# A change to a kernel

A Trainium2 kernel in raw Bass. Each change is traced through the code before it is run; then its result is given, and at the end why.

## The inputs

From the reference program:

~~~python
kernel_name = 'mk_recurrent_d1_jaxref_r8_b58ba0'
_drawn_inputs = setup_inputs
def setup_inputs(seed: int=0):
    np.random.seed(seed)
    _w = jnp.asarray
    def _L0_attn_setup():
        import jax, jax.numpy as jnp
        import numpy as np
        EMBED_DIM = 256
        NUM_HEADS = 32
        HEAD_DIM = EMBED_DIM // NUM_HEADS
        BATCH = 2
        SEQ_LEN = 256
        key = jax.random.key(seed)
        ks = jax.random.split(key, 5)
        scale = 1.0 / np.sqrt(EMBED_DIM)
        x = jax.random.normal(ks[0], (BATCH, SEQ_LEN, EMBED_DIM), dtype=jnp.float32)
        Wq = jax.random.normal(ks[1], (EMBED_DIM, EMBED_DIM), dtype=jnp.float32) * scale
        Wk = jax.random.normal(ks[2], (EMBED_DIM, EMBED_DIM), dtype=jnp.float32) * scale
        Wv = jax.random.normal(ks[3], (EMBED_DIM, EMBED_DIM), dtype=jnp.float32) * scale
        Wo = jax.random.normal(ks[4], (EMBED_DIM, EMBED_DIM), dtype=jnp.float32) * scale
        return {'x': x, 'Wq': Wq, 'Wk': Wk, 'Wv': Wv, 'Wo': Wo}
    _L0_attn_in = _L0_attn_setup()
    def _L0_ffn_setup():
        import jax, jax.numpy as jnp
        import numpy as np
        N_GROUP = 8
        TOPK_GROUP = 3
        TOP_K = 6
        ROUTED_SCALE = 1.0
        key = jax.random.key(seed)
        ks = jax.random.split(key, 8)
        B, S, H, I, E = (2, 256, 256, 128, 32)
        SI = 2 * I
        s = 0.02
        return {'hidden_states': jax.random.normal(ks[0], (B, S, H), jnp.float32), 'gate_weight': jax.random.normal(ks[1], (E, H), jnp.float32) * s, 'w1': jax.random.normal(ks[2], (E, I, H), jnp.float32) * s, 'w2': jax.random.normal(ks[3], (E, H, I), jnp.float32) * s, 'w3': jax.random.normal(ks[4], (E, I, H), jnp.float32) * s, 'sw1': jax.random.normal(ks[5], (SI, H), jnp.float32) * s, 'sw2': jax.random.normal(ks[6], (H, SI), jnp.float32) * s, 'sw3': jax.random.normal(ks[7], (SI, H), jnp.float32) * s}
    _L0_ffn_in = _L0_ffn_setup()
    _d = {'L0_attn_x': _L0_attn_in['x'], 'L0_attn_Wq': _L0_attn_in['Wq'], 'L0_attn_Wk': _L0_attn_in['Wk'], 'L0_attn_Wv': _L0_attn_in['Wv'], 'L0_attn_Wo': _L0_attn_in['Wo'], 'L0_ffn_gate_weight': _L0_ffn_in['gate_weight'], 'L0_ffn_w1': _L0_ffn_in['w1'], 'L0_ffn_w2': _L0_ffn_in['w2'], 'L0_ffn_w3': _L0_ffn_in['w3'], 'L0_ffn_sw1': _L0_ffn_in['sw1'], 'L0_ffn_sw2': _L0_ffn_in['sw2'], 'L0_ffn_sw3': _L0_ffn_in['sw3']}
    _x0 = _d['L0_attn_x']
    _d['L0_attn_x'] = jax.random.normal(jax.random.fold_in(jax.random.key(seed), 1), (8, 512, 256), dtype=_x0.dtype)
    del _x0
    return _d
def setup_inputs(seed=0):
    import zlib
    import numpy as np
    out = dict(_drawn_inputs(seed))
    spreads = {}
    factors = {'L0_attn_Wq': 7.196,
     'L0_attn_Wk': 7.267,
     'L0_attn_Wv': 7.167,
     'L0_attn_Wo': 7.189,
     'L0_ffn_gate_weight': 8.0,
     'L0_ffn_w1': 8.0,
     'L0_ffn_w2': 8.0,
     'L0_ffn_w3': 8.0,
     'L0_ffn_sw1': 7.606,
     'L0_ffn_sw2': 7.551,
     'L0_ffn_sw3': 7.53}
    for name, (base, spread) in spreads.items():
        noise = np.random.default_rng([zlib.crc32(name.encode()), seed]).standard_normal(out[name].shape)
        drawn = base * np.exp(spread * noise) if base else spread * noise
        out[name] = jnp.asarray(drawn.astype(out[name].dtype))
    for name, factor in factors.items():
        out[name] = (out[name] * factor).astype(out[name].dtype)
    return out
~~~

## The kernel

This version passes the check below. Parts that the changes do not touch are left out, as marked.

~~~python
from contextlib import ExitStack
import numpy as np
import concourse.bass as bass
from concourse import mybir
ALU = mybir.AluOpType
ACT = mybir.ActivationFunctionType
F32 = mybir.dt.float32
BF16 = mybir.dt.bfloat16
F16 = mybir.dt.float16
I32 = mybir.dt.int32
I16 = mybir.dt.int16
AX_X = mybir.AxisListType.X
P = 128
B, S, H = 8, 512, 256
T = B * S
TILES = T // P
TB = S // P
HC = H // P
E, I, SI = 32, 128, 256
GROUPS, TOP_GROUPS, TOP_K = 8, 3, 6
PER_GROUP = E // GROUPS
HEAD_DIM = 8
SCALE = 1.0 / float(np.sqrt(HEAD_DIM))
EPS = 1e-5
XN_RING = 2
BATCH_ROWS = TB * TOP_K
WEXP = HC * 2 * I + H
PART = 256
EB = E // B
HALF = EB // 2
X_UP, W_UP = 256.0, 64.0
PARTS = ((0, 0), (0, 1), (1, 0))
SHARED = ((0, 0), (1, 0), (0, 1))
SLOT_TILES = T * TOP_K // P + E
PAIRS, DEEP = SLOT_TILES // 2, 6
RING = 2 * DEEP
FIELDS, FIELD = 6, 5
WORDS = -(-SLOT_TILES // FIELDS)
GATHERS = TILES * TOP_K
GATHER_PAIRS = GATHERS // 2
GATH_RING = 16
BEHIND = 4 * DEEP + 2
SLOTS = SLOT_TILES * P
FIRST_PAGES = tuple(-(-((t + 1) * TOP_K + E - 1) // 4) * 4 for t in range(TB))
WARM = 28
def registers(nc, engine, table, at, n, most):
    return nc.values_load_multi_w_load_instructions(
        table[0:1, bass.ds(at, n)], engines=[engine], min_val=0, max_val=most,
        skip_runtime_bounds_check_because="the tables' entries are bounded where they are computed")[1]
def in_steps(*stages):
    for s in range(min(-lead for _, lead, _ in stages), max(n - lead for _, lead, n in stages)):
        for stage, lead, n in stages:
            if 0 <= s + lead < n:
                stage(s + lead)
def gated_attention_moe(nc, x, wq, wk_, wvT, wo, gwT, wexp, sw13T, sw2T, out):
    with ExitStack() as ctx:
        def sb(name, shape, dt=F32):
            return ctx.enter_context(nc.sbuf_tensor(name, shape, dt))
        def sem(name):
            return ctx.enter_context(nc.semaphore(name))
        def sems(name, n):
            return [sem(f"{name}{i}") for i in range(n)]
        slots_d = nc.dram_tensor("slots_d", [SLOTS, H], F32).ap()
        slots16_d = slots_d.bitcast(F16)
        ysh_d = nc.dram_tensor("ysh_d", [T, H], F32).ap()
        table_d = nc.dram_tensor("table_d", [2 * WORDS], I16).ap()
# ... lines 67 to 72 left out
        def carve(n, dt=F32):
            places["at"] += n
            v = early[:, places["at"] - n:places["at"]]
            return v if dt == F32 else v.bitcast(dt)
        def chunks(v, c=HC):
            return v.rearrange("p (c n) -> p c n", c=c)
        split_0 = carve(TB * H)
        xn = [chunks(carve(TB * H), TB) for _ in range(XN_RING)][::-1]
        xnT = [chunks(carve(HC * S)) for _ in range(2)]
        w_q, w_k, w_vT, w_o, sw2 = (chunks(carve(HC * H)) for _ in range(5))
        raw_at = (XN_RING * TB * H, 2 * HC * S + (1 + XN_RING) * TB * H + 5 * HC * H)
        raw_last = [early[:, at:at + HALF * WEXP].rearrange("p (e c) -> p e c", e=HALF) for at in raw_at]
        sw13_raw = w_all[:, (E - 2) * WEXP:(E - 2) * WEXP + 2 * HC * SI]
        sw13 = sb("sw13", [P, 2, 2, HC, SI], F16)
        xnT16 = sb("xnT16", [P, 2, HC, S], F16)
        g_w = sb("g_w", [P, HC, E])
        pad = sb("pad", [P, H])
        ident = sb("ident", [P, P])
        tri = sb("tri", [P, P], BF16)
        ones = sb("ones", [P, P], BF16)
        work = sb("work", [P, 9 * 512 + 1024])
        def part(at, n, c=None):
            return chunks(work[:, at:at + n], c) if c else work[:, at:at + n]
        g_s, a_s, p_s = (part(512 * k, 512, HC) for k in range(3))
        r_s, m_s = a_s, p_s
        silu_s = [part(1536 + 512 * k, 512) for k in range(2)]
        hT_s = part(2560, 1024, HC)
        y_s = part(3584, 1024, TB)
        split = [v.rearrange("p (t c) -> p t c", t=TB) for v in (split_0, part(4608, 1024))]
        split16 = [v.bitcast(F16).rearrange("p (t s c) -> p t s c", t=TB, s=2) for v in (split_0, part(4608, 1024))]
        mx, nmx, rsum, rinv = (sb(n, [P, HC]) for n in ("mx", "nmx", "rsum", "rinv"))
        xT = part(0, RING * H).bitcast(F16).rearrange("p (k c n) -> p k c n", k=DEEP, c=2 * HC)
        at = RING * H
        silu_e, h_e = ([part(at + (2 * n + k) * 2 * I, 2 * I, 2) for k in range(2)] for n in range(2))
        at += 8 * I
        hT_e = [part(at + 2 * P * k, 2 * P).bitcast(F16).rearrange("p (s h n) -> p s h n", s=2, h=2) for k in range(2)]
        at += 4 * P
        assert at <= work.shape[1]
        gath = early[:, 0:GATH_RING * H].rearrange("p (k c) -> p k c", k=GATH_RING)
        at = raw_at[0] + HALF * WEXP
        w_packed = early[0:1, at:at + WORDS]
        assert at + WORDS <= GATH_RING * H <= (1 + XN_RING) * TB * H + HC * S
        at = (1 + XN_RING) * TB * H + HC * S
        y_e = early[:, at:at + RING * H].rearrange("p (k c) -> p k c", k=DEEP)
        at += RING * H
        x_l, ysh_l, g_l, o_l = ([early[:, at + (2 * n + k) * H:at + (2 * n + k + 1) * H] for k in range(2)] for n in range(4))
        assert at + 8 * H <= places["at"] + HALF * WEXP
        w16 = w_all[:].bitcast(F16)
        full, gfull = TB * E, TB * GROUPS
        logits, shifted, scores, masked, gt, eq, pref, sel = (carve(full) for _ in range(8))
# ... lines 123 to 143 left out
        at = places["at"] - BATCH_ROWS * E - 5 * gfull - 7 * full
# ... lines 145 to 147 left out
        gain = sb("gain", [P, 3])
        tile_i = sb("tile_i", [P, 3], I32)
        tile_row = sb("tile_row", [P, 3])
        expert_i = sb("expert_i", [P, 3], I32)
        two = sb("two", [P, 1])
        acc = sb("acc", [P, 2, H])
        table = sb("table", [P, 1], I16)
        stats = sb("stats", [P, TB, 6])
        mv = sb("mv", [P, TB, 2])
        var, std, rough, newt, rstd, shift = (sb(n, [P, TB]) for n in ("var", "std", "rough", "newt", "rstd", "shift"))
        ps = ctx.enter_context(nc.psum_tensor("ps", [P, 8, 512], F32))
        s_const = sem("s_const")
        s_w = sem("s_w")
        s_gw = sem("s_gw")
        s_wexp = sem("s_wexp")
        s_wlast = sem("s_wlast")
        s_whi = sem("s_whi")
        s_wlo = sem("s_wlo")
        s_x = sems("s_x", B)
        s_stats = sem("s_stats")
        s_ln = sem("s_ln")
        s_var = sem("s_var")
        s_warm = sem("s_warm")
        s_std = sem("s_std")
        s_rstd = sem("s_rstd")
# ... lines 173 to 192 left out
        s_zero = sem("s_zero")
        s_first_pads = sems("s_first_pads", TB)
        s_pads = sems("s_pads", B)
        s_split_hi, s_split = sem("s_split_hi"), sem("s_split")
        s_disp = sems("s_disp", XN_RING)
        s_g_ps, s_a_ps, s_s_ps, s_r_ps, s_m_ps = (sem(f"s_{n}_ps") for n in "gasrm")
        s_g, s_a, s_p, s_r, s_m = (sem(f"s_{n}") for n in "gaprm")
        s_ab_ps = sem("s_ab_ps")
        s_silu = sem("s_silu")
        s_h = sem("s_h")
        s_y_ps = sem("s_y_ps")
        s_y = sem("s_y")
        s_at_ps = sem("s_at_ps")
        s_at = sem("s_at")
        s_mx = sem("s_mx")
        s_nmx = sem("s_nmx")
        s_ex = sem("s_ex")
        s_ri = sem("s_ri")
        s_ysh = sems("s_ysh", 2)
        s_slot = sems("s_slot", DEEP)
        s_eab_ps, s_ehT_ps, s_ey_ps = (sem(n) for n in ("s_eab_ps", "s_ehT_ps", "s_ey_ps"))
        s_esilu, s_eh = (sem(n) for n in ("s_esilu", "s_eh"))
        s_ehThi, s_ehT, s_ey = (sem(n) for n in ("s_ehThi", "s_ehT", "s_ey"))
        s_store = sems("s_store", DEEP)
        s_gath = sems("s_gath", GATH_RING)
        s_xl, s_yshl, s_out = (sems(n, 2) for n in ("s_xl", "s_yshl", "s_out"))
        s_acc, s_gate, s_sg, s_o = (sem(n) for n in ("s_acc", "s_gate", "s_sg", "s_o"))
        def turned_half(v, n):
            return v[:, :, 2 * n * P:(2 * n + 2) * P]
        def turned_psum(n):
            return chunks(ps[:, 2 + n, :])
        def count_bank(b):
            return 2 if b == 0 else 5
        def weights_of(b, low):
            return w16[:, b * (EB * 2 * WEXP):(b + 1) * (EB * 2 * WEXP)].rearrange(
                "p (e c) -> p e c", e=EB)[:, :, low * WEXP:(low + 1) * WEXP]
        def raw_weights(b):
            return w_all[:, (b + 1) * (EB * WEXP):(b + 2) * (EB * WEXP)].rearrange("p (e c) -> p e c", e=EB)
        def rank_of(at):
            return at - at % TOP_K + TOP_K - 1 - at % TOP_K
        def up(p):
            return ps[:, 2 + p % 2, :].rearrange("p (h w n) -> p h w n", h=2, w=2)
        def rows_of(b):
            return s_all[:, b * TB * H:(b + 1) * TB * H]
        block = ctx.enter_context(nc.Block())
        ENG = mybir.EngineType
        @block.sync
        def _(sp):
            def load_x(b):
                sp.dma_start(rows_of(b).rearrange("p (t c) -> p t c", c=H), x_b[b]).then_inc(s_x[b], 16)
            load_x(0)
# ... lines 244 to 279 left out
            sp.dma_start(w_packed.bitcast(I16), table_d.unsqueeze(0)).then_inc(s_tables, 16)
            sp.wait_ge(s_tables, 16)
            for k in range(XN_RING):
                sp.wait_ge(s_disp[k], 16 * BATCH_ROWS * (B // XN_RING))
            sp.wait_ge(s_at, 2 * B)
            for k in range(2):
                sp.wait_ge(s_ysh[k], 16 * (B // 2))
            sp.wait_ge(s_wlo, B * EB)
            def rows_of_pair(p):
                return slots_d[p * (2 * P):(p + 1) * (2 * P), :].rearrange("(h p) c -> p h c", p=P)
            def load_slots(p):
                k = p % DEEP
                if p >= DEEP:
                    sp.wait_ge(s_eab_ps, p - DEEP + 1)
                sp.dma_start_transpose(xT[:, k], slots16_d[p * (2 * P):(p + 1) * (2 * P), :]).then_inc(s_slot[k], 16)
            def store_y(p):
                sp.wait_ge(s_ey, p + 1)
                sp.dma_start(rows_of_pair(p), y_e[:, p % DEEP, :].rearrange("p (h c) -> p h c", h=2)).then_inc(
                    s_store[p % DEEP], 16)
            def load_shared(q):
                if q % 3 == 2:
                    t = q // 3
                    if t >= 2:
                        sp.wait_ge(s_acc, t * TOP_K - 2 * TOP_K + 1)
                    sp.dma_start(ysh_l[t % 2], ysh_t[t]).then_inc(s_yshl[t % 2], 16)
            def load_x_again(q):
                if q % 3 == 0:
                    t = q // 3
                    if t >= 2:
                        sp.wait_ge(s_o, t - 1)
                    sp.dma_start(x_l[t % 2], x_t[t]).then_inc(s_xl[t % 2], 16)
            def store_out(q):
                if q % 3 == 0:
                    t = q // 3
                    sp.wait_ge(s_o, t + 1)
                    sp.dma_start(out_t[t], o_l[t % 2]).then_inc(s_out[t % 2], 16)
            in_steps((store_y, -2, PAIRS), (load_slots, DEEP, PAIRS), (load_shared, -BEHIND + DEEP, GATHER_PAIRS),
                     (load_x_again, -BEHIND, GATHER_PAIRS), (store_out, -BEHIND - DEEP, GATHER_PAIRS))
            for k in range(2):
                sp.wait_ge(s_out[k], 16 * (TILES // 2))
        @block.gpsimd
        def _(pool):
            pool.memset(ident[:], 0.0).then_inc(s_const, 1)
            pool.memset(pad[:], 0.0).then_inc(s_const, 1)
            pool.memset(tri[:], 1.0).then_inc(s_const, 1)
            pool.memset(ones[:], 1.0).then_inc(s_const, 1)
            for r in (restart, restart4, restart8):
                pool.memset(r[:], 1.0).then_inc(s_const, 1)
            pool.iota(tile_i[:], pattern=[[P, 3]], base=0, channel_multiplier=3 * P).then_inc(s_const, 1)
            pool.wait_ge(s_const, 8)
            pool.affine_select(out=ident[:], in_=ident[:], compare_op=ALU.not_equal, fill=1.0,
                               base=0, pattern=[[-1, P]], channel_multiplier=1).then_inc(s_const, 1)
            pool.affine_select(out=tri[:], in_=tri[:], compare_op=ALU.is_gt, fill=0.0,
                               base=0, pattern=[[1, P]], channel_multiplier=-1).then_inc(s_const, 1)
            for r, n in ((restart, E), (restart4, TB), (restart8, GROUPS)):
                pool.memset(r[:].rearrange("p (t e) -> p t e", e=n)[:, :, 0:1], 0.0).then_inc(s_const, 1)
            def let_pass(b, n):
                nxt = b + 1 < B
                due = {4: (s_s_ps, b + 1), 8: (s_y_ps, 2 * b + 1), 10: (s_r_ps, b + 1), 12: (s_y_ps, 2 * b + 2),
                       14: (s_m_ps, b + 1), 18: (s_at_ps, 2 * b + 2)}
                if nxt:
                    due.update({2: (s_xt_ps, 2 * b + 4), 6: (s_lg_ps, b + 2), 16: (s_cnt, b + 2),
                                20: (s_ab_ps, HC * b + HC + 1), 22: (s_a_ps, b + 2)})
                if b == 0:
                    n -= 4
                if n in due:
                    pool.wait_ge(*due[n])
            for b in range(B):
                pool.wait_ge(s_split, b + 1)
                pool.wait_ge(s_slots, b + 1)
                if b >= 1:
                    pool.wait_ge(s_pads[b], 16)
                for t in range(TB):
                    if b == 0:
                        pool.wait_ge(s_first_pads[t], 16)
                    for k in range(TOP_K):
                        at = b * BATCH_ROWS + t * TOP_K + k
                        let_pass(b, t * TOP_K + k)
                        pool.indirect_dma_start(slots_d[:, :], bass.IndirectOffsetOnAxis(ap=slot_at[:, at:at + 1], axis=0),
                                                split[b % XN_RING][:, t, :], None).then_inc(s_disp[b % XN_RING], 16)
            stored = 0
            for at in range(GATHERS):
                pages = at + E
                complete = min(-(-pages // 2), PAIRS)
                for pair in range(stored, complete):
                    pool.wait_ge(s_store[pair % DEEP], 16 * (pair // DEEP + 1))
                stored = complete
                if at >= GATH_RING:
                    pool.wait_ge(s_acc, at - GATH_RING + 1)
                ahead = at // 2 + 20
                if at % 2 == 0:
                    pool.wait_ge(s_eab_ps, min(ahead + 1, PAIRS))
                else:
                    pool.wait_ge(s_ehT_ps, min(ahead, PAIRS))
                pool.indirect_dma_start(gath[:, at % GATH_RING, :], None, slots_d[:, :],
                                        bass.IndirectOffsetOnAxis(ap=slot_at[:, rank_of(at):rank_of(at) + 1], axis=0)
                                        ).then_inc(s_gath[at % GATH_RING], 16)
        @block.scalar
        def _(act):
            act.dma_start(g_w[:], gwT.rearrange("(c p) n -> p c n", p=P)).then_inc(s_gw, 16)
            def root(b):
                act.wait_ge(s_var, b + 1)
                act.activation(std[:], var[:], ACT.Sqrt).then_inc(s_std, 1)
            def normal(b, n):
                act.wait_ge(s_rstd, b)
                if b >= XN_RING:
                    act.wait_ge(s_split, b - XN_RING + 1)
                    act.wait_ge(s_g_ps, (b - XN_RING + 1) * HC)
                for t in (2 * n, 2 * n + 1):
                    act.activation(xn[b % XN_RING][:, t, :], rows_of(b)[:, t * H:(t + 1) * H], ACT.Identity,
                                   bias=shift[:, t:t + 1], scale=rstd[:, t:t + 1]).then_inc(s_xn, 1)
            def weights_of_rows(b):
                act.wait_ge(s_ri, b + 1)
                for c in range(HC):
                    act.activation(p_s[:, c, :], p_s[:, c, :], ACT.Copy, scale=rinv[:, c:c + 1]).then_inc(s_p, 1)
            def split_high(b):
                act.wait_ge(s_xn, b * TB + TB)
                if b >= XN_RING:
                    act.wait_ge(s_disp[b % XN_RING], 16 * BATCH_ROWS * (b // XN_RING))
                act.activation(split16[b % XN_RING][:, :, 0, :], xn[b % XN_RING], ACT.Copy, scale=X_UP).then_inc(s_split_hi, 1)
            def turned(b):
                for n in range(2):
                    act.wait_ge(s_xt_ps, b * 2 + n + 1)
                    act.activation(turned_half(xnT[b % 2], n), turned_psum(n), ACT.Copy).then_inc(s_xt, 1)
            def gate_scores(b):
                act.wait_ge(s_lg_ps, b + 1)
                if b >= 1:
                    act.wait_ge(s_shift, b)
                act.activation(logits, ps[:, 4, 0:full], ACT.Copy).then_inc(s_lg, 1)
                for n in range(2):
                    act.activation(turned_half(xnT16[:, 0], n), turned_psum(n), ACT.Copy, scale=X_UP).then_inc(s_xthi, 1)
                act.wait_ge(s_shift, b + 1)
                act.activation(expd, shifted, ACT.Exp).then_inc(s_exp, 1)
                if b + 1 < B:
                    root(b + 1)
            def high_weights(b):
                act.wait_ge(s_wexp, b * 16 + 16)
                if b >= 1:
                    act.wait_ge(s_wlo, b * EB)
                act.activation(weights_of(b, 0), raw_weights(b), ACT.Copy, scale=W_UP).then_inc(s_whi, 1)
            def high_weights_last():
                act.wait_ge(s_wlast, 32)
                act.wait_ge(s_wlo, (B - 1) * EB)
                for k in range(2):
                    act.activation(weights_of(B - 1, 0)[:, k * HALF:(k + 1) * HALF], raw_last[k], ACT.Copy,
                                   scale=W_UP).then_inc(s_whi, 1)
            def gram(b):
                act.wait_ge(s_g_ps, b * HC + HC)
                act.activation(g_s, chunks(ps[:, 0, :]), ACT.Copy).then_inc(s_g, 1)
            def batch(b):
                last = b == B - 1
                if not last:
                    act.dma_start(w_all[:, (b + 1) * (EB * WEXP):(b + 2) * (EB * WEXP)],
                                  wexp[:, b * (EB * WEXP):(b + 1) * (EB * WEXP)]).then_inc(s_wexp, 16)
                act.wait_ge(s_a_ps, b + 1)
                act.activation(a_s, chunks(ps[:, 1, :]), ACT.Copy).then_inc(s_a, 1)
                for m in range(HC):
                    act.wait_ge(s_ab_ps, b * HC + m + 1)
                    act.activation(silu_s[m], ps[:, 4 + 2 * m, :], ACT.Silu, scale=1.0 / (X_UP * W_UP)).then_inc(s_silu, 1)
                if not last:
                    turned(b + 1)
                act.wait_ge(s_nmx, b + 1)
                for c in range(HC):
                    act.activation(p_s[:, c, :], ps[:, 0, c * H:(c + 1) * H], ACT.Exp, bias=nmx[:, c:c + 1],
                                   scale=SCALE, accum_out=rsum[:, c:c + 1]).then_inc(s_ex, 1)
                if not last:
                    gate_scores(b + 1)
                weights_of_rows(b)
                if not last:
                    split_high(b + 1)
                if last:
                    high_weights_last()
                for n in range(2):
                    if n == 0 and b == 0:
                        for t in range(TB):
                            act.wait_ge(s_first_pads[t], 16)
                    elif n == 0:
                        act.wait_ge(s_ysh[(b - 1) % 2], 16 * ((b - 1) // 2) + 16)
                    act.wait_ge(s_y_ps, b * 2 + n + 1)
                    act.activation(y_s[:, 2 * n:2 * n + 2, :],
                                   ps[:, 6 + n, :].rearrange("p (t c) -> p t c", c=H), ACT.Copy).then_inc(s_y, 1)
                    if n == 0:
                        act.wait_ge(s_r_ps, b + 1)
                        act.activation(r_s, chunks(ps[:, 1, :]), ACT.Copy).then_inc(s_r, 1)
                act.wait_ge(s_y, b * 2 + 2)
                act.dma_start(ysh_b[b], y_s).then_inc(s_ysh[b % 2], 16)
                if b + 2 < B:
                    normal(b + 2, 0)
                act.wait_ge(s_m_ps, b + 1)
                act.activation(m_s, chunks(ps[:, 1, :]), ACT.Copy).then_inc(s_m, 1)
                if b + 2 < B:
                    normal(b + 2, 1)
                if not last:
                    gram(b + 1)
                for n in range(2):
                    act.wait_ge(s_at_ps, b * 2 + n + 1)
                    act.activation(rows_of(b)[:, n * 2 * H:(n + 1) * 2 * H], ps[:, 2 + n, :], ACT.Copy).then_inc(s_at, 1)
                if not last:
                    high_weights(b)
# ... lines 479 to 481 left out
            root(0)
            act.wait_ge(s_sw_raw, 16)
            act.activation(sw13[:, 0].rearrange("p w c n -> p (w c n)"), sw13_raw, ACT.Copy, scale=W_UP).then_inc(s_swhi, 1)
            turned(0)
            act.activation(nmx[:, 0:1], pad[:, 0:1], ACT.Exp).then_inc(s_warm, 1)
            gate_scores(0)
            split_high(0)
            gram(0)
            for n in range(2):
                normal(1, n)
            for b in range(B):
                batch(b)
            def silu(p):
                if p >= 2:
                    act.wait_ge(s_eh, p - 1)
                act.wait_ge(s_eab_ps, p + 1)
                act.activation(silu_e[p % 2], up(p)[:, :, 0, :], ACT.Silu,
                               scale=1.0 / (X_UP * W_UP)).then_inc(s_esilu, 1)
            def gate(q):
                if q % 3 == 2:
                    t = q // 3
                    if t >= 2:
                        act.wait_ge(s_o, t - 1)
                    act.wait_ge(s_acc, t * TOP_K + TOP_K)
                    act.activation(g_l[t % 2], acc[:, t % 2, :], ACT.Silu).then_inc(s_gate, 1)
            def turned_hidden(p):
                if p >= 2:
                    act.wait_ge(s_ey_ps, p - 1)
                act.wait_ge(s_ehT_ps, p + 1)
                act.activation(hT_e[p % 2][:, 0].rearrange("p h n -> p (h n)"), ps[:, 4 + p % 2, 0:2 * P],
                               ACT.Copy).then_inc(s_ehThi, 1)
            def evict(p):
                if p >= DEEP:
                    act.wait_ge(s_store[p % DEEP], p // DEEP * 16)
                act.wait_ge(s_ey_ps, p + 1)
                act.activation(y_e[:, p % DEEP, :], ps[:, 6 + p % 2, :], ACT.Copy).then_inc(s_ey, 1)
            in_steps((silu, 1, PAIRS), (gate, -BEHIND, GATHER_PAIRS), (turned_hidden, 0, PAIRS),
                     (evict, -1, PAIRS))
        @block.tensor
        def _(pe):
            pe.wait_ge(s_const, 13)
            def turn(b):
                for n in range(2):
                    pe.wait_ge(s_xn, b * TB + 2 * n + 2)
                    if n == 0 and b >= 2:
                        pe.wait_ge(s_at, b * 2 - 2)
                    elif n == 0 and b == 1:
                        pe.wait_ge(s_pos, 1)
                    for t in range(2):
                        for c in range(HC):
                            mm = pe.transpose(ps[:, 2 + n, (c * 2 + t) * P:(c * 2 + t + 1) * P],
                                              xn[b % XN_RING][:, 2 * n + t, c * P:(c + 1) * P], ident[:])
                    mm.then_inc(s_xt_ps, 1)
            def gate(b):
                if b == 0:
                    pe.wait_ge(s_gw, 16)
                else:
                    pe.wait_ge(s_h, b * HC - 1)
                for t in range(TB):
                    if t % 2 == 0:
                        pe.wait_ge(s_xt, b * 2 + t // 2 + 1)
                    for c in range(HC):
                        mm = pe.matmul(ps[:, 4, t * E:(t + 1) * E], xnT[b % 2][:, c, t * P:(t + 1) * P],
                                       g_w[:, c, :], start=(c == 0), stop=(c == HC - 1))
                mm.then_inc(s_lg_ps, 1)
            def count(b):
                pe.wait_ge(s_sel, b + 1)
                pe.matmul(ps[:, count_bank(b), 0:full], ones[:], sel16[:], start=True, stop=True)
                pe.matmul(ps[:, count_bank(b), full:2 * full], tri[:], sel16[:], start=True, stop=True).then_inc(s_cnt, 1)
            def product(bank, lhs, rhs, done):
                for m in range(HC):
                    for k in range(HC):
                        mm = pe.matmul(ps[:, bank, m * H:(m + 1) * H], lhs[:, k, m * P:(m + 1) * P], rhs[:, k, :],
                                       start=(k == 0), stop=(k == HC - 1))
                mm.then_inc(done, 1)
            def shared_up(m):
                for w in range(2):
                    for n, (w_low, x_low) in enumerate(PARTS):
                        for k in range(HC):
                            mm = pe.matmul(ps[:, 4 + 2 * m + w, :], sw13[:, w_low, w, k, m * P:(m + 1) * P],
                                           xnT16[:, x_low, k, :], start=(n == 0 and k == 0), stop=(n == 2 and k == HC - 1))
                mm.then_inc(s_ab_ps, 1)
            def half_by_tile(n, bank, lhs, rhs, done):
                for t in range(2):
                    for k in range(HC):
                        at = (2 * n + t) * P
                        mm = pe.matmul(ps[:, bank + n, t * H:(t + 1) * H], lhs[:, k, at:at + P], rhs[:, k, :],
                                       start=(k == 0), stop=(k == HC - 1))
                mm.then_inc(done, 1)
            def gram(b, m):
                for t in range(TB):
                    mm = pe.matmul(ps[:, 0, m * H:(m + 1) * H], xn[b % XN_RING][:, t, m * P:(m + 1) * P],
                                   xn[b % XN_RING][:, t, :], start=(t == 0), stop=(t == TB - 1))
                mm.then_inc(s_g_ps, 1)
            def batch(b):
                last = b == B - 1
                pe.wait_ge(s_lg, b + 1)
                if b >= 1:
                    pe.wait_ge(s_pos, b + 1)
                pe.wait_ge(s_xtlo, b * 2 + 2)
                shared_up(0)
                if b == 0:
                    count(b)
                pe.wait_ge(s_g, b + 1)
                if b >= 1:
                    pe.wait_ge(s_m, b)
                product(1, g_s, w_k, s_a_ps)
                if b >= 1:
                    pe.wait_ge(s_y, b * 2)
                shared_up(1)
                if not last:
                    turn(b + 1)
                pe.wait_ge(s_a, b + 1)
                product(0, w_q, a_s, s_s_ps)
                if not last:
                    gate(b + 1)
                pe.wait_ge(s_h, b * HC + HC)
                half_by_tile(0, 6, hT_s, sw2, s_y_ps)
                pe.wait_ge(s_p, b * HC + HC)
                product(1, p_s, w_o, s_r_ps)
                half_by_tile(1, 6, hT_s, sw2, s_y_ps)
                pe.wait_ge(s_r, b + 1)
                product(1, w_vT, r_s, s_m_ps)
                if not last:
                    gram(b + 1, 0)
                    gram(b + 1, 1)
                    count(b + 1)
                pe.wait_ge(s_m, b + 1)
                if not last:
                    pe.wait_ge(s_xtlo, b * 2 + 4)
                else:
                    pe.wait_ge(s_at, b * 2)
                for n in range(2):
                    half_by_tile(n, 2, xnT[b % 2], m_s, s_at_ps)
            for _ in range(WARM):
                pe.transpose(ps[:, 7, 0:P], ident[:], ident[:])
            turn(0)
            gate(0)
            for m in range(HC):
                gram(0, m)
            pe.wait_ge(s_w, 16 * 5)
            pe.wait_ge(s_swlo, 1)
            for b in range(B):
                batch(b)
            pe.wait_ge(s_tables, 16)
            pe.wait_ge(s_wlo, B * EB)
            pe.wait_ge(s_at, 2 * B)
            pe.wait_ge(s_y, 2 * B)
            half = WORDS // 2
            packed = [word for at in (0, half)
                      for word in registers(nc, ENG.PE, w_packed.bitcast(I32), at, half, (1 << 31) - 1)]
            def weights_at(tile):
                word, n = packed[tile // FIELDS], tile % FIELDS
                return ((word >> (16 * (n // 3) + FIELD * (n % 3))) & (E - 1)) * (2 * WEXP)
            def hidden(p):
                pe.wait_ge(s_slot[p % DEEP], p // DEEP * 16 + 16)
                if p >= 2:
                    pe.wait_ge(s_eh, p - 1)
                for h in range(2):
                    at = weights_at(2 * p + h)
                    for k in range(HC):
                        for n, (x_low, w_low) in enumerate(SHARED):
                            mm = pe.matmul(ps[:, 2 + p % 2, h * 2 * I:(h + 1) * 2 * I], xT[:, p % DEEP, x_low * HC + k, h * P:(h + 1) * P],
                                           w16[:, bass.ds(at + (w_low * WEXP + k * 2 * I), 2 * I)],
                                           start=(n == 0 and k == 0), stop=(n == 2 and k == HC - 1))
                mm.then_inc(s_eab_ps, 1)
            def turn_hidden(p):
                pe.wait_ge(s_eh, p + 1)
                if p >= 2:
                    pe.wait_ge(s_ehT, p - 1)
                for h in range(2):
                    mm = pe.transpose(ps[:, 4 + p % 2, h * P:(h + 1) * P], h_e[p % 2][:, h, :], ident[:])
                mm.then_inc(s_ehT_ps, 1)
            def expert_out(p):
                pe.wait_ge(s_ehT, p + 1)
                if p >= 2:
                    pe.wait_ge(s_ey, p - 1)
                for h in range(2):
                    at = weights_at(2 * p + h)
                    for n, (h_low, w_low) in enumerate(SHARED):
                        mm = pe.matmul(ps[:, 6 + p % 2, h * H:(h + 1) * H], hT_e[p % 2][:, h_low, h, :],
                                       w16[:, bass.ds(at + (w_low * WEXP + HC * 2 * I), H)],
                                       start=(n == 0), stop=(n == 2))
                mm.then_inc(s_ey_ps, 1)
            in_steps((turn_hidden, 0, PAIRS), (expert_out, -1, PAIRS), (hidden, 2, PAIRS))
        @block.vector
        def _(dve):
            links = {"n": 0}
            def then(ins):
                links["n"] += 1
                ins.then_inc(s_chain, 1)
                dve.wait_ge(s_chain, links["n"])
            def spread_of(b):
                dve.wait_ge(s_x[b], 16)
                for t in range(TB):
                    ins = dve.bn_stats(stats[:, t, :], rows_of(b)[:, t * H:(t + 1) * H])
                then(ins)
                if b >= 1:
                    dve.wait_ge(s_xn, b * TB)
                for t in range(TB):
                    ins = dve.bn_aggr(mv[:, t, :], stats[:, t, :])
                then(ins)
                dve.tensor_scalar(var[:], mv[:, :, 1], EPS, None, ALU.add).then_inc(s_var, 1)
            def spread_root(b):
                dve.wait_ge(s_std, b + 1)
                then(dve.reciprocal(rough[:], std[:]))
                then(dve.tensor_tensor(newt[:], rough[:], rough[:], ALU.mult))
                then(dve.tensor_tensor(newt[:], newt[:], var[:], ALU.mult))
                then(dve.tensor_scalar(newt[:], newt[:], -0.5, 1.5, ALU.mult, ALU.add))
                then(dve.tensor_tensor(rstd[:], rough[:], newt[:], ALU.mult))
            def normal(b):
                for t in range(TB):
                    dve.tensor_scalar(xn[b][:, t, :], rows_of(b)[:, t * H:(t + 1) * H],
                                      mv[:, t, 0:1], rstd[:, t:t + 1], ALU.subtract, ALU.mult).then_inc(s_xn, 1)
            def moved_mean():
                dve.scalar_tensor_tensor(shift[:], mv[:, :, 0], -1.0, rstd[:], ALU.mult, ALU.mult).then_inc(s_rstd, 1)
            def by(v, n):
                return v.rearrange("p (t e) -> p t e", e=n)
            def spread(v, n):
                return v.unsqueeze(2).to_broadcast([P, v.shape[1], n])
            def every_tile(v):
                return v.unsqueeze(1).to_broadcast([P, TB, E])
            def choose(vals, n, k, above, same, prefix, chosen, again):
                for t in range(TB):
# ... lines 706 to 735 left out
                def by_expert(v):
                    return v.rearrange("p (e t) -> p e t", t=TB)
                def by_tile(v):
                    return v.rearrange("p (e t) -> p t e", t=TB)
# ... lines 740 to 779 left out
            def split_low(b):
                dve.wait_ge(s_split_hi, b + 1)
                for t in range(TB):
                    ins = dve.scalar_tensor_tensor(split16[b % XN_RING][:, t, 1, :], xn[b % XN_RING][:, t], X_UP,
                                                   split16[b % XN_RING][:, t, 0, :], ALU.mult, ALU.subtract)
                ins.then_inc(s_split, 1)
# ... lines 786 to 788 left out
                def every_rank(v):
                    return by(v, E).unsqueeze(2).to_broadcast([P, TB, TOP_K, E])
# ... lines 791 to 801 left out
            def page_table():
# ... lines 803 to 813 left out
                dve.scalar_tensor_tensor(table[:], gain[:, 2:3], float(1 << 2 * FIELD), two[:],
                                         ALU.mult, ALU.add).then_inc(s_table, 1)
            def hidden(b, m):
                dve.wait_ge(s_silu, b * HC + m + 1)
                dve.scalar_tensor_tensor(hT_s[:, m, :], ps[:, 5 + 2 * m, :], 1.0 / (X_UP * W_UP), silu_s[m],
                                         ALU.mult, ALU.mult).then_inc(s_h, 1)
            def low_part(low, raw, high):
                for c in range(WEXP // PART):
                    part_of = slice(c * PART, (c + 1) * PART)
                    ins = dve.scalar_tensor_tensor(low[:, part_of], raw[:, part_of], W_UP, high[:, part_of],
                                                   ALU.mult, ALU.subtract)
                ins.then_inc(s_wlo, 1)
            def low_weights(b):
                dve.wait_ge(s_whi, b + 1)
                for e in range(EB):
                    low_part(weights_of(b, 1)[:, e], raw_weights(b)[:, e], weights_of(b, 0)[:, e])
            def low_weights_last():
                for k in range(2):
                    dve.wait_ge(s_whi, B + k)
                    for e in range(HALF):
                        low_part(weights_of(B - 1, 1)[:, k * HALF + e], raw_last[k][:, e],
                                 weights_of(B - 1, 0)[:, k * HALF + e])
            def batch(b):
                hidden(b, 0)
                hidden(b, 1)
                dve.wait_ge(s_s_ps, b + 1)
                dve.tensor_reduce(mx[:], chunks(ps[:, 0, :]), AX_X, ALU.max).then_inc(s_mx, 1)
                dve.wait_ge(s_mx, b + 1)
                dve.tensor_scalar(nmx[:], mx[:], -SCALE, None, ALU.mult).then_inc(s_nmx, 1)
                if b == 0:
                    weigh(0)
                if b + 2 < B:
                    spread_of(b + 2)
                dve.wait_ge(s_ex, b * HC + HC)
                dve.reciprocal(rinv[:], rsum[:]).then_inc(s_ri, 1)
                if b == B - 1:
                    low_weights(b - 1)
                    page_table()
                    low_weights_last()
                    return
                route(b + 1)
                split_low(b + 1)
                if b >= 1:
                    low_weights(b - 1)
                if b + 2 < B:
                    spread_root(b + 2)
                    moved_mean()
                place(b + 1)
                weigh(b + 1)
            dve.memset(y_s, 0.0).then_inc(s_zero, 1)
            spread_of(0)
            spread_root(0)
            normal(0)
            dve.wait_ge(s_swhi, 1)
            dve.scalar_tensor_tensor(sw13[:, 1].rearrange("p w c n -> p (w c n)"), sw13_raw, W_UP,
                                     sw13[:, 0].rearrange("p w c n -> p (w c n)"), ALU.mult, ALU.subtract).then_inc(s_swlo, 1)
            spread_of(1)
            dve.wait_ge(s_const, 13)
            dve.tensor_copy(tile_row[:], tile_i[:])
            dve.memset(first[:], 0.0)
            for v in (grown, moved):
                dve.memset(v[:, :, 0:1], 0.0)
            dve.memset(steps[:, 0:1], 0.0)
            route(0)
            split_low(0)
            spread_root(1)
            moved_mean()
            place(0)
            for b in range(B):
                batch(b)
            def sums(q):
                t, k = q // 3, q // 3 % 2
                if q % 3 == 0:
# ... lines 887 to 889 left out
                for at in (2 * q, 2 * q + 1):
# ... lines 891 to 893 left out
                    dve.scalar_tensor_tensor(acc[:, k, :], gath[:, at % GATH_RING, :], wk[:, rank_of(at):rank_of(at) + 1],
                                             ysh_l[k] if at % TOP_K == 0 else acc[:, k, :], ALU.mult, ALU.add).then_inc(s_acc, 1)
                if q % 3 == 1 and t >= 1:
                    finish(t - 1)
            def finish(t):
                k = t % 2
                dve.wait_ge(s_gate, t + 1)
                dve.tensor_tensor(g_l[k], g_l[k], s_all[:, t * H:(t + 1) * H], ALU.mult).then_inc(s_sg, 1)
                dve.wait_ge(s_sg, t + 1)
                dve.wait_ge(s_xl[k], 16 * (t // 2) + 16)
                if t >= 2:
                    dve.wait_ge(s_out[k], 16 * (t // 2))
                dve.tensor_tensor(o_l[k], g_l[k], x_l[k], ALU.add).then_inc(s_o, 1)
            def hidden_rows(p):
                dve.wait_ge(s_esilu, p + 1)
                if p >= 2:
                    dve.wait_ge(s_ehT_ps, p - 1)
                dve.scalar_tensor_tensor(h_e[p % 2], up(p)[:, :, 1, :], 1.0 / (X_UP * W_UP),
                                         silu_e[p % 2], ALU.mult, ALU.mult).then_inc(s_eh, 1)
            def low_hidden(p):
                dve.wait_ge(s_ehThi, p + 1)
                dve.tensor_tensor(hT_e[p % 2][:, 1].rearrange("p h n -> p (h n)"), ps[:, 4 + p % 2, 0:2 * P],
                                  hT_e[p % 2][:, 0].rearrange("p h n -> p (h n)"), ALU.subtract).then_inc(s_ehT, 1)
            in_steps((sums, -BEHIND, GATHER_PAIRS), (hidden_rows, 1, PAIRS), (low_hidden, 0, PAIRS))
            finish(TILES - 1)
def kernel(L0_attn_x, L0_attn_Wq, L0_attn_Wk, L0_attn_Wv, L0_attn_Wo, L0_ffn_gate_weight, L0_ffn_w1, L0_ffn_w2,
           L0_ffn_w3, L0_ffn_sw1, L0_ffn_sw2, L0_ffn_sw3):
    import concourse.bacc as bacc
    from concourse.bass_utils import run_bass_kernel_spmd as run
    def lay(a):
        return np.ascontiguousarray(a)
    a = {
        "x": lay(np.asarray(L0_attn_x).reshape(T, H)),
        "wq": lay(np.asarray(L0_attn_Wq)),
        "wk": lay(np.asarray(L0_attn_Wk)),
        "wvT": lay(np.asarray(L0_attn_Wv).T),
        "wo": lay(np.asarray(L0_attn_Wo)),
        "gwT": lay(np.asarray(L0_ffn_gate_weight).T),
    }
    w13 = np.stack([np.asarray(L0_ffn_w1), np.asarray(L0_ffn_w3)])
    w13 = w13.reshape(2, E, I, HC, P).transpose(4, 1, 3, 0, 2).reshape(P, E, HC * 2 * I)
    w2 = np.asarray(L0_ffn_w2).transpose(2, 0, 1)
    a["wexp"] = lay(np.concatenate([w13, w2], axis=2).reshape(P, E * WEXP))
    a["sw13T"] = lay(np.stack([np.asarray(L0_ffn_sw1).T, np.asarray(L0_ffn_sw3).T]))
    a["sw2T"] = lay(np.asarray(L0_ffn_sw2).T)
    nc = bacc.Bacc("TRN2", target_bir_lowering=False, num_devices=1)
    aps = [nc.dram_tensor(f"in_{n}", v.shape, mybir.dt.from_np(v.dtype), kind="ExternalInput").ap() for n, v in a.items()]
    out = nc.dram_tensor("out", (T, H), F32, kind="ExternalOutput").ap()
    gated_attention_moe(nc, *aps, out)
    r = run(nc, [{f"in_{n}": v for n, v in a.items()}], core_ids=[0])
    return r.results[0]["out"].reshape(B, S, H)
~~~

## The check

Each version is built for the chip and then run in the instruction-level simulator with its race detector on. The run must end, and the outputs must be finite and agree with the reference within bounds. A version can fail by a data race, a semaphore race, a deadlock, NaN or inf, wrong values, a read of memory that it has not written, or a refusal by the build. The simulator fills memory that was never written with NaN and refuses most reads of bytes that still belong to an earlier tile.

## Change 1, to the kernel above

~~~diff
--- before.py
+++ after.py
@@ -26,6 +26,7 @@
 BATCH_ROWS = TB * TOP_K
 WEXP = HC * 2 * I + H
 PART = 256
+BY_DMA = 18
 EB = E // B
 HALF = EB // 2
 X_UP, W_UP = 256.0, 64.0
@@ -88,6 +89,7 @@
         g_w = sb("g_w", [P, HC, E])
         pad = sb("pad", [P, H])
         ident = sb("ident", [P, P])
+        ident16 = sb("ident16", [P, P], F16)
         tri = sb("tri", [P, P], BF16)
         ones = sb("ones", [P, P], BF16)
         work = sb("work", [P, 9 * 512 + 1024])
@@ -101,8 +103,12 @@
         split = [v.rearrange("p (t c) -> p t c", t=TB) for v in (split_0, part(4608, 1024))]
         split16 = [v.bitcast(F16).rearrange("p (t s c) -> p t s c", t=TB, s=2) for v in (split_0, part(4608, 1024))]
         mx, nmx, rsum, rinv = (sb(n, [P, HC]) for n in ("mx", "nmx", "rsum", "rinv"))
+        slot = part(0, RING * H, RING)
         xT = part(0, RING * H).bitcast(F16).rearrange("p (k c n) -> p k c n", k=DEEP, c=2 * HC)
+        slot16 = part(0, RING * H).bitcast(F16).rearrange("p (k s c) -> p k s c", k=RING, s=2)
         at = RING * H
+        xT_on = [part(at + 2 * H * k, 2 * H).bitcast(F16).rearrange("p (c n) -> p c n", c=2 * HC) for k in range(2)]
+        at += 4 * H
         silu_e, h_e = ([part(at + (2 * n + k) * 2 * I, 2 * I, 2) for k in range(2)] for n in range(2))
         at += 8 * I
         hT_e = [part(at + 2 * P * k, 2 * P).bitcast(F16).rearrange("p (s h n) -> p s h n", s=2, h=2) for k in range(2)]
@@ -157,6 +163,7 @@
         var, std, rough, newt, rstd, shift = (sb(n, [P, TB]) for n in ("var", "std", "rough", "newt", "rstd", "shift"))
         ps = ctx.enter_context(nc.psum_tensor("ps", [P, 8, 512], F32))
         s_const = sem("s_const")
+        s_ident16 = sem("s_ident16")
         s_w = sem("s_w")
         s_gw = sem("s_gw")
         s_wexp = sem("s_wexp")
@@ -210,8 +217,8 @@
         s_ri = sem("s_ri")
         s_ysh = sems("s_ysh", 2)
         s_slot = sems("s_slot", DEEP)
-        s_eab_ps, s_ehT_ps, s_ey_ps = (sem(n) for n in ("s_eab_ps", "s_ehT_ps", "s_ey_ps"))
-        s_esilu, s_eh = (sem(n) for n in ("s_esilu", "s_eh"))
+        s_eT_ps, s_eab_ps, s_ehT_ps, s_ey_ps = (sem(n) for n in ("s_eT_ps", "s_eab_ps", "s_ehT_ps", "s_ey_ps"))
+        s_eT, s_esilu, s_eh = sems("s_eT", 2), sem("s_esilu"), sem("s_eh")
         s_ehThi, s_ehT, s_ey = (sem(n) for n in ("s_ehThi", "s_ehT", "s_ey"))
         s_store = sems("s_store", DEEP)
         s_gath = sems("s_gath", GATH_RING)
@@ -228,6 +235,10 @@
                 "p (e c) -> p e c", e=EB)[:, :, low * WEXP:(low + 1) * WEXP]
         def raw_weights(b):
             return w_all[:, (b + 1) * (EB * WEXP):(b + 2) * (EB * WEXP)].rearrange("p (e c) -> p e c", e=EB)
+        def turned_pair(p):
+            return ps[:, p % 2, :].bitcast(F16)
+        def copies(p):
+            return (p - BY_DMA) // 2 + 1
         def rank_of(at):
             return at - at % TOP_K + TOP_K - 1 - at % TOP_K
         def up(p):
@@ -289,9 +300,14 @@
                 return slots_d[p * (2 * P):(p + 1) * (2 * P), :].rearrange("(h p) c -> p h c", p=P)
             def load_slots(p):
                 k = p % DEEP
-                if p >= DEEP:
+                if p >= BY_DMA + DEEP:
+                    sp.wait_ge(s_eT_ps, p - DEEP - BY_DMA + 1)
+                elif p >= DEEP:
                     sp.wait_ge(s_eab_ps, p - DEEP + 1)
-                sp.dma_start_transpose(xT[:, k], slots16_d[p * (2 * P):(p + 1) * (2 * P), :]).then_inc(s_slot[k], 16)
+                if p < BY_DMA:
+                    sp.dma_start_transpose(xT[:, k], slots16_d[p * (2 * P):(p + 1) * (2 * P), :]).then_inc(s_slot[k], 16)
+                else:
+                    sp.dma_start(slot[:, 2 * k:2 * k + 2, :], rows_of_pair(p)).then_inc(s_slot[k], 16)
             def store_y(p):
                 sp.wait_ge(s_ey, p + 1)
                 sp.dma_start(rows_of_pair(p), y_e[:, p % DEEP, :].rearrange("p (h c) -> p h c", h=2)).then_inc(
@@ -491,6 +507,11 @@
                 normal(1, n)
             for b in range(B):
                 batch(b)
+            def copy_even(p):
+                if p >= BY_DMA and p % 2 == 0:
+                    act.wait_ge(s_eab_ps, p - 1)
+                    act.wait_ge(s_eT_ps, p - BY_DMA + 1)
+                    act.activation(xT_on[0].rearrange("p c n -> p (c n)"), turned_pair(p), ACT.Copy).then_inc(s_eT[0], 1)
             def silu(p):
                 if p >= 2:
                     act.wait_ge(s_eh, p - 1)
@@ -515,7 +536,7 @@
                     act.wait_ge(s_store[p % DEEP], p // DEEP * 16)
                 act.wait_ge(s_ey_ps, p + 1)
                 act.activation(y_e[:, p % DEEP, :], ps[:, 6 + p % 2, :], ACT.Copy).then_inc(s_ey, 1)
-            in_steps((silu, 1, PAIRS), (gate, -BEHIND, GATHER_PAIRS), (turned_hidden, 0, PAIRS),
+            in_steps((copy_even, 2, PAIRS), (silu, 1, PAIRS), (gate, -BEHIND, GATHER_PAIRS), (turned_hidden, 0, PAIRS),
                      (evict, -1, PAIRS))
         @block.tensor
         def _(pe):
@@ -623,6 +644,7 @@
             pe.wait_ge(s_swlo, 1)
             for b in range(B):
                 batch(b)
+            pe.wait_ge(s_ident16, 1)
             pe.wait_ge(s_tables, 16)
             pe.wait_ge(s_wlo, B * EB)
             pe.wait_ge(s_at, 2 * B)
@@ -633,15 +655,31 @@
             def weights_at(tile):
                 word, n = packed[tile // FIELDS], tile % FIELDS
                 return ((word >> (16 * (n // 3) + FIELD * (n % 3))) & (E - 1)) * (2 * WEXP)
+            def turn_rows(p):
+                if p >= BY_DMA:
+                    if p >= BY_DMA + 2:
+                        pe.wait_ge(s_eT[p % 2], copies(p - 2))
+                    pe.wait_ge(s_slot[p % DEEP], p // DEEP * 16 + 16)
+                    for low in range(2):
+                        for c in range(HC):
+                            for h in range(2):
+                                at = ((low * HC + c) * 2 + h) * P
+                                mm = pe.transpose(turned_pair(p)[:, at:at + P],
+                                                  slot16[:, 2 * (p % DEEP) + h, low, c * P:(c + 1) * P], ident16[:])
+                    mm.then_inc(s_eT_ps, 1)
             def hidden(p):
-                pe.wait_ge(s_slot[p % DEEP], p // DEEP * 16 + 16)
+                if p < BY_DMA:
+                    pe.wait_ge(s_slot[p % DEEP], p // DEEP * 16 + 16)
+                else:
+                    pe.wait_ge(s_eT[p % 2], copies(p))
+                x_halves = xT[:, p % DEEP] if p < BY_DMA else xT_on[p % 2]
                 if p >= 2:
                     pe.wait_ge(s_eh, p - 1)
                 for h in range(2):
                     at = weights_at(2 * p + h)
                     for k in range(HC):
                         for n, (x_low, w_low) in enumerate(SHARED):
-                            mm = pe.matmul(ps[:, 2 + p % 2, h * 2 * I:(h + 1) * 2 * I], xT[:, p % DEEP, x_low * HC + k, h * P:(h + 1) * P],
+                            mm = pe.matmul(ps[:, 2 + p % 2, h * 2 * I:(h + 1) * 2 * I], x_halves[:, x_low * HC + k, h * P:(h + 1) * P],
                                            w16[:, bass.ds(at + (w_low * WEXP + k * 2 * I), 2 * I)],
                                            start=(n == 0 and k == 0), stop=(n == 2 and k == HC - 1))
                 mm.then_inc(s_eab_ps, 1)
@@ -663,7 +701,7 @@
                                        w16[:, bass.ds(at + (w_low * WEXP + HC * 2 * I), H)],
                                        start=(n == 0), stop=(n == 2))
                 mm.then_inc(s_ey_ps, 1)
-            in_steps((turn_hidden, 0, PAIRS), (expert_out, -1, PAIRS), (hidden, 2, PAIRS))
+            in_steps((turn_hidden, 0, PAIRS), (expert_out, -1, PAIRS), (turn_rows, 3, PAIRS), (hidden, 2, PAIRS))
         @block.vector
         def _(dve):
             links = {"n": 0}
@@ -870,6 +908,7 @@
             spread_of(1)
             dve.wait_ge(s_const, 13)
             dve.tensor_copy(tile_row[:], tile_i[:])
+            dve.tensor_copy(ident16[:], ident[:]).then_inc(s_ident16, 1)
             dve.memset(first[:], 0.0)
             for v in (grown, moved):
                 dve.memset(v[:, :, 0:1], 0.0)
@@ -904,6 +943,11 @@
                 if t >= 2:
                     dve.wait_ge(s_out[k], 16 * (t // 2))
                 dve.tensor_tensor(o_l[k], g_l[k], x_l[k], ALU.add).then_inc(s_o, 1)
+            def copy_odd(p):
+                if p >= BY_DMA and p % 2 == 1:
+                    dve.wait_ge(s_eab_ps, p - 1)
+                    dve.wait_ge(s_eT_ps, p - BY_DMA + 1)
+                    dve.tensor_copy(xT_on[1].rearrange("p c n -> p (c n)"), turned_pair(p)).then_inc(s_eT[1], 1)
             def hidden_rows(p):
                 dve.wait_ge(s_esilu, p + 1)
                 if p >= 2:
@@ -914,7 +958,7 @@
                 dve.wait_ge(s_ehThi, p + 1)
                 dve.tensor_tensor(hT_e[p % 2][:, 1].rearrange("p h n -> p (h n)"), ps[:, 4 + p % 2, 0:2 * P],
                                   hT_e[p % 2][:, 0].rearrange("p h n -> p (h n)"), ALU.subtract).then_inc(s_ehT, 1)
-            in_steps((sums, -BEHIND, GATHER_PAIRS), (hidden_rows, 1, PAIRS), (low_hidden, 0, PAIRS))
+            in_steps((sums, -BEHIND, GATHER_PAIRS), (copy_odd, 2, PAIRS), (hidden_rows, 1, PAIRS), (low_hidden, 0, PAIRS))
             finish(TILES - 1)
 def kernel(L0_attn_x, L0_attn_Wq, L0_attn_Wk, L0_attn_Wv, L0_attn_Wo, L0_ffn_gate_weight, L0_ffn_w1, L0_ffn_w2,
            L0_ffn_w3, L0_ffn_sw1, L0_ffn_sw2, L0_ffn_sw3):
~~~

### Trace

1. The hunks in order.
 - `BY_DMA = 18`, the pair from which loading changes.
 - `ident16`, [128,128] F16, 256 bytes a partition.
 - `slot` and `slot16`, further views of `work[0:3072]`; `xT_on`, two buffers of 512 words. `silu_e`, `h_e`, `hT_e` move up by 1024 words.
 - Semaphores `s_ident16`, `s_eT_ps`, `s_eT[0..1]`.
 - `turned_pair` (PSUM banks 0 and 1 as F16) and `copies`.
 - SP `load_slots`: plain DMA from pair 18, with a new wait.
 - ACT `copy_even`, lead 2; PE wait on `s_ident16`; PE `turn_rows`, lead 3; `hidden` switches wait and operand.
 - DVE writes `ident16`; `copy_odd`, lead 2.

2. Constants. `SLOT_TILES` = 4096*6/128 + 32 = 224, `PAIRS` = 112, `DEEP` = 6, `RING` = 12, `BEHIND` = 26. `work` has 5632 words. The carving is 3072 + 1024 (`xT_on`) + 1024 (`silu_e`, `h_e`) + 512 (`hT_e`) = 5632, so `assert at <= work.shape[1]` holds with equality. The only visible SBUF growth is 256 bytes; the total cannot be formed because carving lines are left out.

3. Does the shift land on live bytes? `silu_e` is now 4096–4608, `h_e` 4608–5120, `hT_e` 5120–5632. `part(4608, 1024)` is `split[1]`, which the dispatch DMAs read; `y_s` is 3584–4608 and `hT_s` 2560–3584. Before its first `load_slots`, SP waits `s_disp[k]` at 16*24*4 for both k, all of `s_ysh`, and `s_at`. The first `silu_e` write follows `s_eab_ps`, hence `hidden(0)`, hence `s_slot[0]`, hence those waits. `h_e` follows `s_esilu`, and `hT_e` follows `s_ehT_ps`. Every new overlap inherits the chain. `xT_on` is first written for pair 18, behind the same chain.

4. Does the ring mix layouts safely? Load 18 writes slot 0, last holding transposed pair 12. It takes `elif p >= DEEP` and waits `s_eab_ps >= 13`, which is `hidden(12)` complete. Load 23 waits for 18, pair 17. Load 24 takes the new branch: `s_eT_ps >= 24 - 6 - 18 + 1 = 1`, the transposes of pair 18, the only reader of that plain data. Load 111 waits for 88, pair 105. Each slot's next DMA follows a reader that waited for the full earlier count, so `s_slot[k]` never has two DMAs in flight.

5. Do the layouts agree? `rows_of_pair` gives [P,2,256], as does `slot[:, 2k:2k+2, :]`. Each F32 row holds 512 F16 values, high then low, which `slot16` reads as `(k s c)`. `turn_rows` writes column `((low*HC + c)*2 + h)*128`; the largest is 896, ending at 1024 F16 = 2048 bytes, one bank. Read as `(c n)` with n = 256, this is chunk `low*HC + c`, column `h*128`, exactly `x_halves[:, x_low*HC + k, h*P:(h+1)*P]`.

6. Are the operands legal? Data, identity and transpose output are all F16. The Trainium skill's PSUM page says transposes write the input dtype, in pairs of 2-byte elements filling a word; here each output is unit-step, even in length, and starts at a multiple of 256 bytes, so each element lands in its place. The transpose clears the bank's bits, but no accumulation is open in banks 0 and 1 by then: later matmuls use 2/3, 4/5 and 6/7. ACT and DVE only read PSUM as F16, which is permitted, and write SBUF.

7. Could a PE write meet an engine read in bank 0 or 1? `copies(18)` = 1, `copies(19)` = 1, `copies(20)` = 2, `copies(111)` = 47. `turn_rows(20)` waits `s_eT[0] >= 1`, the copy of 18; `turn_rows(111)` waits `s_eT[1] >= copies(109)` = 46, the copy of 109. For the first use, the attention readers of bank 0 and bank 1 precede `s_p`, `s_m` and the final `s_at`, which PE or its chain has awaited. The copies wait `s_eT_ps >= p - 17`, the count including pair p; the increment sits on the last transpose, and matmuls complete in order according to the tensor engine page.

8. Is `xT_on` guarded both ways? `hidden(p)` waits `s_eT[p%2] >= copies(p)`. The copy for p waits `s_eab_ps >= p - 1`, that is `hidden(p-2)` complete, the previous reader of that parity. At p = 20 this is 19, pair 18. Each `s_eT` element is raised by one engine only, so no wait can be met by another's increment.

9. Deadlock across PE and ACT? At PE step s: `turn_hidden(s)`, `expert_out(s-1)`, `turn_rows(s+3)`, `hidden(s+2)`. `turn_rows(s+3)` needs copy s+1, issued at ACT or DVE step s-1. `hidden(s+2)` needs copy s+2, at step s, ahead of `silu(s+1)`. That copy needs `turn_rows(s+2)` (PE step s-1) and `hidden(s)` (PE step s-2). ACT's step s-1 needs `s_ehT_ps` for s-1 and `s_ey_ps` for s-2, both PE step s-1. At s = 16: `copy_even(18)` needs `s_eab_ps >= 17`, given at PE step 14. All needs point back.

10. Deadlock through DVE? `copy_odd(s+2)` stands behind `sums(s-26)`, a new dependency of `hidden`. With q = s-26, the pool's gathers wait for `s_eab_ps >= q+21 = s-5`, `s_ehT_ps >= q+20 = s-6`, and stores up to pair q+16 = s-10, all earlier than PE step s. `finish` runs at q = 3t+4 and needs `gate(t)` at q = 3t+2, two steps before, and `s_out` from SP four steps before. The interior of `sums` is partly left out and not guessed at.

11. Deadlock through SP? `turn_rows(s+3)` needs load s+3, SP step s-3, one step tighter than formerly. There SP needs `store_y(s-5)` (evicted at ACT step s-4), `load_slots` waiting on `turn_rows(s-3)` or, in the changeover, `hidden(s-3)`, and outputs finished at DVE step s-5. All precede PE step s. At the tail each stage stops at its own n.

12. `ident16`: DVE copies it after `dve.wait_ge(s_const, 13)`, the last of the thirteen constant increments, so `ident` is complete. PE waits `s_ident16 >= 1` before any `turn_rows`.

13. Could the transpose bring in a NaN? The rows transposed are those the DMA transpose loaded before, routed tokens or pads, and `store_y(p)` overwrites pair p only after it was consumed. Fewer DMA transposes remain, all on SP's queue, so no second transposing stream appears.

14. Weighing. No fault was met. The riskiest new access is the copy into `xT_on` over a buffer `hidden(p-2)` reads, closed by `wait_ge(s_eab_ps, p - 1)`; next is the moved `h_e`/`hT_e` over `split[1]`, closed by SP's `s_disp` waits. Remaining doubt lies in the unformed space total and the left-out lines. The forecast is a pass.

Verdict before the run: it passes the check (chance of passing: 90 in 100).

### Result

The version passed the check. It also gave the right result on a Trainium2 chip.

## Why change 1 passed

A near version failed with a data race:

~~~text
PsumBankConflict: PSUM bank conflict (core 0): PE WRITE(ps) and the earlier Activation READ(ps) both use PSUM bank 0, partitions 0-31, and nothing orders them: the earlier instruction is Activation instruction #281 and engine PE is only synchronized with Activation instructions through #279.
Prior Instruction I-3094 : ACT Activation wait:S[s_eT_ps]>=1 out=[dt.float16@work_set+6144:[[11264, 128], [1, 512]]] in=[dt.float16@ps_set:[[8192, 128], [1, 512]], 0, 1, 0] func=ActivationFunctionType.Copy  update:S[s_eThi]++1
[cut]
~~~

From that version to this one (the hunks that bear on the fault; 4 others are left out):

~~~diff
--- before.py
+++ after.py
@@ -236,6 +236,8 @@
         def raw_weights(b):
             return w_all[:, (b + 1) * (EB * WEXP):(b + 2) * (EB * WEXP)].rearrange("p (e c) -> p e c", e=EB)
-        def turned_part(p, low):
-            return ps[:, low, (p % 2) * 2 * P:(p % 2 + 1) * 2 * P].bitcast(F16)
+        def turned_pair(p):
+            return ps[:, p % 2, :].bitcast(F16)
+        def copies(p):
+            return (p - BY_DMA) // 2 + 1
         def rank_of(at):
             return at - at % TOP_K + TOP_K - 1 - at % TOP_K
@@ -506,10 +508,9 @@
             for b in range(B):
                 batch(b)
-            def copy_high(p):
-                if p >= BY_DMA:
+            def copy_even(p):
+                if p >= BY_DMA and p % 2 == 0:
                     act.wait_ge(s_eab_ps, p - 1)
                     act.wait_ge(s_eT_ps, p - BY_DMA + 1)
-                    act.activation(xT_on[p % 2][:, 0:HC, :].rearrange("p c n -> p (c n)"), turned_part(p, 0), ACT.Copy
-                                   ).then_inc(s_eThi, 1)
+                    act.activation(xT_on[0].rearrange("p c n -> p (c n)"), turned_pair(p), ACT.Copy).then_inc(s_eT[0], 1)
             def silu(p):
                 if p >= 2:
@@ -658,11 +659,11 @@
                 if p >= BY_DMA:
                     if p >= BY_DMA + 2:
-                        pe.wait_ge(s_eThi, p - BY_DMA - 1)
-                        pe.wait_ge(s_eTlo, p - BY_DMA - 1)
+                        pe.wait_ge(s_eT[p % 2], copies(p - 2))
                     pe.wait_ge(s_slot[p % DEEP], p // DEEP * 16 + 16)
                     for low in range(2):
                         for c in range(HC):
                             for h in range(2):
-                                mm = pe.transpose(turned_part(p, low)[:, (c * 2 + h) * P:(c * 2 + h + 1) * P],
+                                at = ((low * HC + c) * 2 + h) * P
+                                mm = pe.transpose(turned_pair(p)[:, at:at + P],
                                                   slot16[:, 2 * (p % DEEP) + h, low, c * P:(c + 1) * P], ident16[:])
                     mm.then_inc(s_eT_ps, 1)
@@ -944,10 +944,9 @@
                     dve.wait_ge(s_out[k], 16 * (t // 2))
                 dve.tensor_tensor(o_l[k], g_l[k], x_l[k], ALU.add).then_inc(s_o, 1)
-            def copy_low(p):
-                if p >= BY_DMA:
+            def copy_odd(p):
+                if p >= BY_DMA and p % 2 == 1:
                     dve.wait_ge(s_eab_ps, p - 1)
                     dve.wait_ge(s_eT_ps, p - BY_DMA + 1)
-                    dve.tensor_copy(xT_on[p % 2][:, HC:2 * HC, :].rearrange("p c n -> p (c n)"), turned_part(p, 1)
-                                    ).then_inc(s_eTlo, 1)
+                    dve.tensor_copy(xT_on[1].rearrange("p c n -> p (c n)"), turned_pair(p)).then_inc(s_eT[1], 1)
             def hidden_rows(p):
                 dve.wait_ge(s_esilu, p + 1)
~~~

The easiest place to break is PSUM banks 0 and 1, where PE transposes one pair while another engine still evacuates a different pair. In this version `ps[:, p % 2, :]` gives each pair a whole bank. From pair 20 on, before writing it, `turn_rows(p)` waits `s_eT[p % 2] >= copies(p - 2)`, the copy of that bank's last user. Pairs 18 and 19 start in different banks, and the copies of p-1 and p never share one.

The near version used `ps[:, low, (p % 2) * 2 * P:...]`: the bank followed the high or low half, and pair parity chose only columns. `turn_rows(19)` had no copy wait, since the guard began at `BY_DMA + 2`. It therefore wrote the second half of bank 0 while ACT could be reading the first half for pair 18. The message shows that read: `wait:S[s_eT_ps]>=1`, input at `ps_set` offset 0, output at 6144 F16, the start of `xT_on[0]`. The PE instruction is not named. By the code it is `turn_rows(19)`, because `turn_rows(20)` waits `s_eThi >= 1`.

The deciding rule, in the message and the Trainium skill's PSUM page, is that two engines must be ordered per bank and 32-partition quadrant; disjoint columns do not help. This version also gave the right result on a chip; no chip run of the near version is shown.

The trace in hindsight. Step 7 decided it: it places the pairs in banks 0 and 1 by parity and ties `turn_rows(20)` to the copy of 18 and `turn_rows(111)` to `copies(109)` = 46. The near version had the waits on the copies of p-2 too (`s_eThi` and `s_eTlo` at `p - BY_DMA - 1`); what it lacked was the placement by parity, so nothing ordered `turn_rows(p)` behind the copy of p-1 in the same bank. The closing step ranks the `xT_on` overwrite as riskiest, while the near run shows the bank reuse to be the point that broke.

The space total, left open in steps 2 and 14, is settled by the build succeeding. The part of `sums` not printed, left open in step 10, caused no deadlock in the simulator or on the chip. No step rested on a guess.

To carry over. When PE output is double-buffered in PSUM and another engine evacuates it, check that the alternation selects a different bank rather than other columns of one bank, and that the wait before each PE write covers every earlier read of that bank, the first two trips included.
